# A change to a kernel

A Trainium2 kernel in raw Bass. Each change is traced through the code before it is run; then its result is given, and at the end why.

## The inputs

The reference program's inputs, by name, type and shape:

~~~text
L0_attn_u: float32 [1, 1024, 256]
L0_attn_in_proj_w: float32 [1288, 256]
L0_attn_out_proj_w: float32 [256, 512]
L0_attn_D: float32 [8]
L0_attn_dt_bias: float32 [8]
L0_attn_A_log: float32 [8]
L0_attn_bnorm_w: float32 [128]
L0_attn_cnorm_w: float32 [128]
L0_attn_ln_w: float32 [256]
L0_attn_ln_b: float32 [256]
L0_ffn_gate_w: float32 [64, 256]
L0_ffn_wg: float32 [64, 256, 96]
L0_ffn_wu: float32 [64, 256, 96]
L0_ffn_wd: float32 [64, 96, 256]
L0_c: float32 [1, 256]
L0_wmod: float32 [256, 1536]
L1_attn_wq_comp: float32 [256, 64]
L1_attn_wq_up: float32 [64, 2048]
L1_attn_wk: float32 [256, 128]
L1_attn_wv: float32 [256, 128]
L1_attn_q_norm_w: float32 [128]
L1_attn_k_norm_w: float32 [128]
L1_attn_sink_logit: float32 [16]
L1_attn_out_w1: float32 [4, 512, 256]
L1_attn_out_w2: float32 [1024, 256]
L1_ffn_gate_W_packed: int32 [2048, 128]
L1_ffn_gate_scales: float32 [2048, 8]
L1_ffn_up_W_packed: int32 [2048, 128]
L1_ffn_up_scales: float32 [2048, 8]
L1_ffn_down_W_packed: int32 [256, 1024]
L1_ffn_down_scales: float32 [256, 64]
L1_c: float32 [1, 256]
L1_wmod: float32 [256, 1536]
~~~

## The kernel

This version passes the check below. Parts that the changes do not touch are left out, as marked.

~~~python
import numpy as np
import concourse.bass as bass
from concourse import mybir
from contextlib import ExitStack
ARENA = 53100
def adaln_two_layers(nc, x_in, w_in, w_out, gate_w, wgu, wd, wmod, ccol, cols, rows, sinks, rope, consts,
                     wqc, wqup, wkv, w1, w2, gpk, upk, dpk, gsc, usc, dsc, out):
    f32, bf16, i16, i32, u32, f16 = (mybir.dt.float32, mybir.dt.bfloat16, mybir.dt.int16, mybir.dt.int32,
                                     mybir.dt.uint32, mybir.dt.float16)
    ALU = mybir.AluOpType
    ACT = mybir.ActivationFunctionType
    AX = mybir.AxisListType.X
    P = 128
    T = x_in.shape[0] // P
    DM = x_in.shape[1]
    KC = DM // P
    DI, H, HD, N = 512, 8, 64, 128
# ... lines 18 to 23 left out
    with ctx:
        def sem(name):
            return ctx.enter_context(nc.semaphore(name))
        with nc.sbuf_tensor("arena", [P, ARENA], f32) as arena:
            pass
        bank = [ctx.enter_context(nc.psum_tensor(f"bank{i}", [P, 512], f32)) for i in range(8)]
        def at(offset, *dims, parts=P):
            n = int(np.prod(dims))
            assert offset + n <= ARENA, (offset, dims)
            v = arena[0:parts, offset:offset + n]
            if len(dims) == 2:
                v = v.rearrange("p (a b) -> p a b", b=dims[1])
            elif len(dims) == 3:
                v = v.rearrange("p (a b c) -> p a b c", b=dims[1], c=dims[2])
            return v
# ... lines 39 to 44 left out
        mod = [at(4096, 6, DM), at(5632, 6, DM)]
# ... lines 46 to 69 left out
        A0 = 10560
        uT = at(A0, KC, T * P)
        zx = at(A0 + 2048, T, 2 * DI)
        zs, xs = zx[:, :, 0:DI], zx[:, :, DI:2 * DI]
        bc = at(A0 + 10240, T, 2 * N + H)
        state = at(A0 + 12352, 2, DI)
        w_in_s = at(A0 + 13376, KC, w_in.shape[2])
        w_out_s = at(A0 + 15952, 4, DM)
        cT = at(A0 + 16976, T, P)
        bT = at(A0 + 18000, T, P)
        bn = at(A0 + 19024, T, P)
        gate_s = at(A0 + 20048, KC, E)
        un = at(A0 + 20176, T, DM)
        Lm = at(A0 + 22224, 2, H * P)
        yT = at(A0 + 26320, 2, DI)
        un_y, yo_s = at(A0 + 20176, 2, DI), at(A0 + 21200, DI)
        junk = at(A0 + 28368, 2, P)
        dt = [at(A0 + 28624 + 64 * i, T * H) for i in range(4)]
        wmod_s = at(A0 + 22224, 2, KC, 6 * DM)
        scb = at(A0 + 12352, 4, P)
        A1 = A0 + 28880
        ss = at(A1, T, 2)
        rbc = at(A1 + 16, T * 2)
        dA = at(A1 + 32, T, H)
# ... lines 94 to 100 stand in the diff
        xdec = [at(XB + 4096 + 512 * t if t < 5 else A0 + 24272 + 512 * (t - 5), DI) for t in range(T - 1)]
        ld_x_wq, ld_con, ld_mod, ld_mod_rest, ld_small, ld_c_w12, ld_cols_wqup, ld_win, ld_wout, ld_gate = map(
            sem, ["ld_x_wq", "ld_con", "ld_mod", "ld_mod_rest", "ld_small", "ld_c_w12", "ld_cols_wqup", "ld_win", "ld_wout", "ld_gate"])
        zero_set, xin_zeroed = sem("zero_set"), sem("xin_zeroed")
        dve_chain, act_chain, pool_chain = sem("dve_chain"), sem("act_chain"), sem("pool_chain")
# ... lines 106 to 111 stand in the diff
        z_ready, xs_ready, bc_ready = map(sem, ["z_ready", "xs_ready", "bc_ready"])
        dt_abs, dt_log, dA_ready, cs_mm, decs_in, decs_ready = map(
            sem, ["dt_abs", "dt_log", "dA_ready", "cs_mm", "decs_in", "decs_ready"])
        rbc_ready, bcn_ready, bcT_mm, bcT_ready = map(sem, ["rbc_ready", "bcn_ready", "bcT_mm", "bcT_ready"])
        csrow_mm, G_mm, L_ready, M_ready = map(sem, ["csrow_mm", "G_mm", "L_ready", "M_ready"])
        xD_ready, xh_ready, xdec_ready, Yd_mm, Yo_mm, yo_ready, st_mm, state_ready, y_ready = map(
            sem, ["xD_ready", "xh_ready", "xdec_ready", "Yd_mm", "Yo_mm", "yo_ready", "st_mm", "state_ready", "y_ready"])
        yT_mm, yT_ready, o_mm, x1_ready = map(sem, ["yT_mm", "yT_ready", "o_mm", "x1_ready"])
        NS = 13
        PAIR = 4 * KC * FI + 2 * DM
        slot_at = [X0 + PAIR * (i + 1) if i < 3 else A0 + PAIR * (i - 3) if i < 6 else X0 if i == 6 else A0 + PAIR * (i - 4) for i in range(NS)]
        wgu_s = [at(o, 2, 2 * KC * FI) for o in slot_at]
        wd_s = [at(o + 4 * KC * FI, 2, DM, parts=FI) for o in slot_at]
        NX = 4
        xg = [at(XB + 5120 + 512 * i, 2, DM) for i in range(2)] + [at(XB + 512 * i, 2, DM) for i in range(2)]
        xgT = [at(XB + 1024 + 512 * i, 4, P) for i in range(2)]
        sg = [at(XB + 2048 + 256 * i, 2, FI) for i in range(2)]
        hid = [at(XB + 2560 + 256 * i, 2, FI) for i in range(2)]
        hidT = [at(XB + 3072 + 256 * i, 2 * P, parts=FI) for i in range(2)]
        ob = [at(XB + 3584 + 512 * i, 2, DM) for i in range(3)]
        NG = E // 4
        h2T = [at(A0 + 28368 + 256 * i, KC, P) for i in range(2)]
        R0 = A0 + 13376
        prob, slotv, wvalid, eqk = (at(R0 + 512 * i, T, E) for i in range(4))
        rest = at(R0 + 2048, E)
        mask_b, run_b = (at(A0 + 27904 + 256 * i, 256).bitcast(bf16).rearrange("p (a b) -> p a b", b=E) for i in range(2))
        top8 = at(A0 + 27344, T, TOPK)
        rmax, rsum = at(A0 + 27408, T), at(A0 + 27416, T)
# ... lines 140 to 151 left out
        gath = [at(A0 + 2048 * i, TOPK, DM) for i in range(2)]
        tmp2 = at(A0 + 11008, DM)
        B0 = A0 + 11520
# ... lines 155 to 159 left out
        D0 = A0 + 23808
# ... lines 161 to 168 left out
        w12_s = at(A0 + 4096, NH, DM)
        w2_s = at(A0 + 8192, 8, DM)
        wqc_s, wkv_s = at(A0 + 10240, KC, 2 * QD), at(A0 + 10496, KC, 2 * P)
# ... lines 172 to 180 left out
        aT = [at(X0 + 9472, NH, P), at(A0 + 8192, NH, P)]
# ... lines 182 to 204 left out
        places = [(A0 + 2048 * i, "gu_hi") for i in range(4)] + [(A0 + 8192, None)] + [(B0 + 2048 * i, "low") for i in range(6)] + [
# ... lines 206 to 209 left out
        gap = ctx.enter_context(nc.sbuf_tensor("gap", [P, A0], f32))
# ... lines 211 to 220 left out
        gu_hi = [at(A0 + 512 * i, 2, 2, P) for i in range(NT)]
# ... lines 222 to 228 left out
        def _(sp):
# ... lines 230 to 232 left out
            sp.dma_start(wmod_s[:, 0, :, 0:2 * DM], thirds[:, 0, :, 0:2 * DM]).then_inc(ld_mod, 16)
# ... lines 234 to 237 left out
            sp.dma_start(wmod_s[:, 0, :, 2 * DM:], thirds[:, 0, :, 2 * DM:]).then_inc(ld_mod_rest, 16)
            sp.dma_start(wmod_s[:, 1], thirds[:, 1]).then_inc(ld_mod_rest, 16)
# ... lines 240 to 294 left out
            for t in range(T):
                sp.wait_ge(fin_ready, t + 1)
                sp.dma_start(out[t * P:(t + 1) * P, :], x[:, t, :]).then_inc(out_stored, 16)
            sp.wait_ge(out_stored, 16 * T)
        @block.gpsimd
        def _(pool):
            pool.memset(zero, 0.0).then_inc(zero_set, 1)
            for v, value in ((ones, 1.0), (eps5, 1e-5), (eps6, 1e-6), (one_c, 1.0)):
                pool.memset(v, value).then_inc(pool_consts, 1)
            pool.memset(ones_b, 1.0).then_inc(pool_consts, 1)
            pool.wait_ge(ld_con, 16)
            pool.tensor_copy(ident_b, ident).then_inc(pool_consts, 1)
            pool.tensor_copy(strict_b, tri_strict).then_inc(pool_consts, 1)
            for b, m in ((mask_ssd_b, mask_ssd), (mask_first_b, mask_first), (mask_win_b, mask_win)):
                pool.tensor_copy(b.rearrange("p (r c) -> p r c", c=P), under(m, 4)).then_inc(pool_consts, 1)
            def by_head(v):
                return v.rearrange("p (a b) -> p a b", b=HD)
            pool.wait_ge(ld_small, 64)
            for t in range(T):
# ... lines 314 to 319 stand in the diff
            pool.wait_ge(ld_wout, 16)
            pool.tensor_tensor(w_out_s, w_out_s, under(mod[0][:, 2, :], 4), ALU.mult).then_inc(wout_ready, 1)
            pool.wait_ge(un_ready, T)
            for t in range(T):
                pool.tensor_tensor(h[:, t, :], h[:, t, :], mod[0][:, 2, :], ALU.mult).then_inc(pool_chain, 1)
                pool.wait_ge(pool_chain, t + 1)
                pool.tensor_tensor(x[:, t, :], x[:, t, :], h[:, t, :], ALU.add).then_inc(xh_ready, 1)
            pool.wait_ge(xin_zeroed, 16)
            for t in range(T):
                pool.wait_ge(slots_ready, t + 1)
                for k in range(TOPK):
                    pool.indirect_dma_start(xin, bass.IndirectOffsetOnAxis(scatter8[:, t, k:k + 1], 0), h[:, t, :], None,
                                            bounds_check=SLOTS - 1, oob_is_err=False).then_inc(scattered, 16)
            def load_rows(g):
                if g >= NX:
                    pool.wait_ge(xgT_mm, g - NX + 1)
                pool.dma_start(xg[g % NX], xin[4 * CAP * g:4 * CAP * (g + 1), :].rearrange("(q p) c -> p q c", p=P))\
                    .then_inc(xg_loaded[g % NX], 16)
            pool.wait_ge(scattered, 16 * T * TOPK)
# ... lines 339 to 379 left out
            for i in range(NT):
                pool.wait_ge(w_hi_ready, i + 1)
                cols = slice(i * P, (i + 1) * P)
                for a, w in enumerate((wg_s, wu_s)):
                    for j in range(2):
                        pool.tensor_tensor(rounded(w[:, j, cols]), w[:, j, cols], rounded(gu_hi[i][:, a, j]), ALU.subtract)
                pool.tensor_tensor(rounded(wdn_s[:, i, :]), wdn_s[:, i, :], rounded(dn_hi[i]), ALU.subtract).then_inc(w_split, 1)
        @block.scalar
        def _(act):
            chained = [0]
            def link(ins):
                chained[0] += 1
                ins.then_inc(act_chain, 1)
                act.wait_ge(act_chain, chained[0])
            def rsqrt(o, i, scale, eps, done):
                link(act.activation(o, i, ACT.Ln, bias=eps, scale=scale))
                act.activation(o, o, ACT.Exp, scale=-0.5).then_inc(done, 1)
            act.preload_act_table_set("natural_log_exp_and_others")
            act.wait_ge(ld_c_w12, 16)
# ... lines 399 to 405 stand in the diff
            copy_mod(0)
            act.wait_ge(ld_cols_wqup, 16)
            for s in range(T + 2):
                if s < T:
                    act.wait_ge(var_ready, 1 + s + 1)
                    rsqrt(rstd[1][:, s:s + 1], mv[1][:, s, 1:2], 1.0, eps5, rstd_ready)
                if 1 <= s <= T:
                    t = s - 1
                    act.wait_ge(rowsT_mm, t + 1)
                    for j in range(KC):
                        act.activation(uT[:, j, t * P:(t + 1) * P], bank[6 + t % 2][:, j * P:(j + 1) * P], ACT.Identity,
                                       scale=cols_s[:, j:j + 1], bias=cols_s[:, 2 + j:3 + j]).then_inc(rowsT_ready, 1)
                if s >= 2:
                    t = s - 2
                    act.wait_ge(proj_bc, t + 1)
                    if t >= 1:
                        act.wait_ge(bc_ready, t)
                    act.activation(bc[:, t, :], bank[t % 2][:, 0:2 * N + H], ACT.Copy)
                    for j in range(2):
                        ins = act.activation(junk[:, j, :], bank[t % 2][:, j * N:(j + 1) * N], ACT.Square,
                                             accum_out=ss[:, t, j:j + 1])
# ... lines 427 to 434 stand in the diff
            act.wait_ge(dt_abs, 1)
# ... lines 436 to 441 stand in the diff
            act.activation(dec, dec, ACT.Exp).then_inc(decs_ready, 1)
            def decay_matrices(t):
                act.wait_ge(csrow_mm, t + 1)
                if t >= 2:
                    act.wait_ge(Yd_mm, t - 1)
                for i in range(H):
                    ins = act.activation(Lm[:, t % 2, i * P:(i + 1) * P], bank[i // 4][:, (i % 4) * P:(i % 4 + 1) * P],
# ... lines 449 to 459 stand in the diff
            for s in range(T + 2):
                if 0 <= s - 2:
                    t = s - 2
                    act.wait_ge(rowsT_mm, T + t + 1)
                    if t >= 2:
                        act.wait_ge(logits_mm, t - 1)
                    for j in range(KC):
                        act.activation(h2T[t % 2][:, j, :], bank[6][:, j * P:(j + 1) * P], ACT.Identity,
                                       scale=h2_cols[:, KC + j:KC + j + 1], bias=h2_cols[:, j:j + 1]).then_inc(rowsT_ready, 1)
                if s + 1 < T:
                    decay_matrices(s + 1)
                if 0 <= s - 2:
                    act.wait_ge(lmax_ready, s - 1)
                    act.activation(prob[:, s - 2, :], prob[:, s - 2, :], ACT.Exp).then_inc(exp_ready, 1)
                if 1 <= s < T:
                    act.wait_ge(Yo_mm, s)
                    if s >= 2:
                        act.wait_ge(y_ready, s)
                    for i in range(H):
                        ins = act.activation(yo_s[:, i * HD:(i + 1) * HD], bank[4][:, i * HD:(i + 1) * HD], ACT.Copy, scale=ecs[:, s, i:i + 1])
                    ins.then_inc(yo_ready, 1)
                if 0 <= s - 1 < T:
# ... lines 482 to 485 left out
                    act.activation(yT[:, t % 2, :], bank[6][:, :], ACT.Copy).then_inc(yT_ready, 1)
# ... lines 487 to 499 left out
            def copy_hidden(g):
# ... lines 501 to 503 left out
                act.activation(hidT[g % 2], bank[4 + g % 2][0:FI, 0:2 * P], ACT.Copy).then_inc(hidT_ready, 1)
            def copy_out(g):
# ... lines 506 to 508 left out
                act.activation(ob[g % 3].rearrange("p a b -> p (a b)"), bank[6 + g % 2][:, :], ACT.Copy).then_inc(ob_ready, 1)
            copy_rows(0)
            for g in range(NG + 1):
# ... lines 512 to 515 left out
                if g < NG:
# ... lines 517 to 520 left out
                    act.activation(sg[g % 2], gate, ACT.Silu).then_inc(sg_ready, 1)
# ... lines 522 to 525 left out
            for q in range(NH // 2):
                act.wait_ge(w12_mm, q + 1)
                act.activation(w12_s[:, 2 * q:2 * q + 2, :].rearrange("p a b -> p (a b)"), bank[q % 4][:, :], ACT.Copy).then_inc(w12_ready, 1)
# ... lines 529 to 538 left out
            def rows_T(t):
                act.wait_ge(rowsT_mm, 2 * T + t + 1)
                act.activation(hT[:, :, WIN + t * P:WIN + (t + 1) * P], bank[2][:, 0:DM].rearrange("p (a b) -> p a b", b=P),
                               ACT.Copy).then_inc(rowsT_ready, 1)
            def copy_narrow(t):
# ... lines 544 to 546 left out
                act.activation(qcT, bank[0][:, 0:P], ACT.Copy).then_inc(qcT_ready, 1)
            def keys(t):
# ... lines 549 to 557 left out
                act.activation(qk[:, NH, :], o, ACT.Copy, scale=rk).then_inc(k_copied, 1)
            def copy_queries_0(t):
# ... lines 560 to 564 left out
                act.activation(qk[:, 0:4, :].rearrange("p a b -> p (a b)"), bank[7][:, :], ACT.Copy).then_inc(q_copied, 1)
            def copy_queries_T_0(t):
# ... lines 567 to 569 left out
                act.activation(qT[:, :, 0:4, :].rearrange("p s a b -> p a s b"),
                               bank[7][:, :].rearrange("p (a s b) -> p a s b", a=4, s=2), ACT.Copy).then_inc(qT_ready, 1)
            def copy_queries_1(t):
# ... lines 573 to 577 left out
                act.activation(qk[:, 4:8, :].rearrange("p a b -> p (a b)"), bank[2][:, :], ACT.Copy).then_inc(q_copied, 1)
            def copy_queries_T_1(t):
# ... lines 580 to 582 left out
                act.activation(qT[:, :, 4:8, :].rearrange("p s a b -> p a s b"),
                               bank[1][:, :].rearrange("p (a s b) -> p a s b", a=4, s=2), ACT.Copy).then_inc(qT_ready, 1)
            def copy_queries_2(t):
# ... lines 586 to 588 left out
                act.activation(qk[:, 8:12, :].rearrange("p a b -> p (a b)"), bank[5][:, :], ACT.Copy).then_inc(q_copied, 1)
            def copy_queries_T_2(t):
# ... lines 591 to 593 left out
                act.activation(qT[:, :, 8:12, :].rearrange("p s a b -> p a s b"),
                               bank[3][:, :].rearrange("p (a s b) -> p a s b", a=4, s=2), ACT.Copy).then_inc(qT_ready, 1)
            def copy_queries_3(t):
# ... lines 597 to 599 left out
                act.activation(qk[:, 12:16, :].rearrange("p a b -> p (a b)"), bank[3][:, :], ACT.Copy).then_inc(q_copied, 1)
            def copy_queries_T_3(t):
# ... lines 602 to 604 left out
                act.activation(qT[:, :, 12:16, :].rearrange("p s a b -> p a s b"),
                               bank[6][:, :].rearrange("p (a s b) -> p a s b", a=4, s=2), ACT.Copy).then_inc(qT_ready, 1)
            def copy_keys_T(t):
                act.wait_ge(qT_mm, 5 * t + 1)
                act.activation(kT[:, WIN + t * P:WIN + (t + 1) * P], bank[3][:, 0:P], ACT.Copy, scale=wqk).then_inc(qT_ready, 1)
# ... lines 610 to 617 left out
            def copy_scales(t):
# ... lines 619 to 621 left out
                act.activation(rx[t % 2], bank[7][:, 0:2 * PR], ACT.Copy).then_inc(rx_ready, 1)
            def values(t):
# ... lines 624 to 627 left out
                act.activation(Vw[(2 * t + 1) % 4], o[:, P:2 * P], ACT.Copy)
                act.activation(Vw[(2 * t) % 4], o[:, 2 * P:3 * P], ACT.Copy).then_inc(v_ready, 1)
# ... lines 630 to 638 left out
            def copy_probs_T_a(t):
# ... lines 640 to 642 left out
                act.activation(PT[:, 0:4, :].rearrange("p a b -> p (a b)"), bank[0][:, :], ACT.Copy)
                act.activation(PT[:, 4:8, :].rearrange("p a b -> p (a b)"), bank[1][:, :], ACT.Copy).then_inc(PT_ready, 1)
            def copy_attended_a(t):
# ... lines 646 to 648 left out
                for i, o in enumerate((bank[7], bank[0])):
                    ins = act.activation(aT[t % 2][:, 8 * i:8 * i + 8, 0:64], o[:, :].rearrange("p (a b) -> p a b", b=64), ACT.Copy)
# ... lines 651 to 660 left out
            def copy_probs_T_b(t):
                act.wait_ge(PT_mm, 2 * t + 2)
                act.wait_ge(av_mm, 2 * t + 1)
                act.activation(PT[:, 0:4, :].rearrange("p a b -> p (a b)"), bank[2][:, :], ACT.Copy)
                act.activation(PT[:, 4:8, :].rearrange("p a b -> p (a b)"), bank[5][:, :], ACT.Copy).then_inc(PT_ready, 1)
            def copy_attended_b(t):
# ... lines 667 to 669 left out
                for i, o in enumerate((bank[0], bank[2])):
                    ins = act.activation(aT[t % 2][:, 8 * i:8 * i + 8, 64:128], o[:, :].rearrange("p (a b) -> p a b", b=64), ACT.Copy)
                ins.then_inc(av_ready, 1)
            def copy_mlp_rows_T(t):
                act.wait_ge(h4T_mm, t + 1)
                act.wait_ge(kv_mm, min(t + 2, T))
                act.activation(hT[:, :, WIN + t * P:WIN + (t + 1) * P], bank[5][:, 0:DM].rearrange("p (a b) -> p a b", b=P),
                               ACT.Copy).then_inc(h4T_ready, 1)
# ... lines 678 to 730 left out
            for n in range(2 * NT):
# ... lines 732 to 735 left out
                if n == 1:
                    act.wait_ge(h4T_mm, T)
                    act.activation(hT[:, :, WIN + (T - 1) * P:WIN + T * P], bank[4][:, 0:DM].rearrange("p (a b) -> p a b", b=P),
                                   ACT.Copy).then_inc(h4T_ready, 1)
        @block.vector
        def _(dve):
            chained = [0]
            def link(ins):
                chained[0] += 1
                ins.then_inc(dve_chain, 1)
                dve.wait_ge(dve_chain, chained[0])
# ... lines 747 to 752 left out
            link(dve.tensor_scalar(silu_t, silu_t, 1.0, None, ALU.add))
            link(dve.reciprocal(silu_t, silu_t))
            link(dve.tensor_tensor(silu_c, silu_t, ccol_s, ALU.mult))
            dve.tensor_copy(scb, over(silu_c, P)).then_inc(silu_ready, 1)
            dve.wait_ge(ld_x_wq, 16)
            for t in range(T):
                ins = moments(x[:, t, :], t, mv[0])
            ins.then_inc(var_ready, 1)
            dve.wait_ge(mod_copied, 1)
            link(dve.tensor_scalar(mod[0][:, 1, :], mod[0][:, 1, :], 1.0, None, ALU.add))
            dve.wait_ge(rstd_ready, 1)
            for t in range(T + 1):
                if t < T:
                    link(normed(h[:, t, :], x[:, t, :], t, mv[0], rstd[0]))
                    link(dve.tensor_tensor(h[:, t, :], h[:, t, :], mod[0][:, 1, :], ALU.mult))
                    link(dve.tensor_tensor(h[:, t, :], h[:, t, :], mod[0][:, 0, :], ALU.add))
                    moments(h[:, t, :], t, mv[1]).then_inc(var_ready, 1)
                if t >= 1:
                    dve.wait_ge(rstd_ready, 1 + t)
                    normed(un[:, t - 1, :], h[:, t - 1, :], t - 1, mv[1], rstd[1]).then_inc(un_ready, 1)
            dve.wait_ge(ld_small, 64)
            dve.wait_ge(ld_cols_wqup, 16)
# ... lines 775 to 793 stand in the diff
            dve.scalar_tensor_tensor(dt[1], dt[0], -1.0, dt[0], ALU.mult, ALU.min).then_inc(dt_abs, 1)
            link(dve.tensor_scalar(dt[0], dt[0], 0.0, None, ALU.max))
            dve.wait_ge(dt_log, 2)
            link(dve.tensor_tensor(dt[3], dt[0], dt[2], ALU.add))
            dve.scalar_tensor_tensor(dA, dtv[3], -1.0, under(nA, T), ALU.mult, ALU.mult).then_inc(dA_ready, 1)
            dve.wait_ge(rbc_ready, 1)
            def bc_norms(t):
                dve.tensor_scalar(bn[:, t, :], bc[:, t, 0:N], rbc[:, 2 * t:2 * t + 1], None, ALU.mult).then_inc(bcn_ready, 1)
                dve.tensor_scalar(bc[:, t, N:2 * N], bc[:, t, N:2 * N], rbc[:, 2 * t + 1:2 * t + 2], None,
                                  ALU.mult).then_inc(bcn_ready, 1)
            bc_norms(0)
            bc_norms(1)
            dve.wait_ge(cs_mm, 1)
            cs, tot = bank[4][:, 0:T * H], bank[4][:, T * H:2 * T * H]
            flat = lambda v: v.rearrange("p a b -> p (a b)")
            link(dve.tensor_scalar(flat(ncs), cs, -1.0, None, ALU.mult))
            dve.tensor_tensor(flat(dec), flat(ncs), tot, ALU.add).then_inc(decs_in, 1)
            for t in range(2, T):
                bc_norms(t)
            for q in range(T // 2):
                dve.wait_ge(bcT_mm, q + 1)
# ... lines 815 to 820 stand in the diff
                dve.wait_ge(L_ready, t + 1)
                dve.wait_ge(G_mm, t + 1)
                dve.tensor_tensor(M, M, under(bank[2][:, 0:P], H), ALU.mult).then_inc(M_ready, 1)
            def state_after(s):
                dve.wait_ge(st_mm, s + 1)
                new = state[:, (s + 1) % 2, :]
                if s == 0:
                    dve.tensor_copy(new, bank[5][:, :]).then_inc(state_ready, 1)
                else:
                    link(dve.tensor_tensor(hd(new), hd(state[:, s % 2, :]), over(etot[:, s, :], HD), ALU.mult))
                    dve.tensor_tensor(new, new, bank[5][:, :], ALU.add).then_inc(state_ready, 1)
            def less_maximum(t):
                logit = bank[6][:, 2 * P:2 * P + E]
                dve.wait_ge(logits_mm, t + 1)
                link(dve.tensor_reduce(rmax[:, t:t + 1], logit, AX, ALU.max))
                dve.tensor_scalar(prob[:, t, :], logit, rmax[:, t:t + 1], None, ALU.subtract).then_inc(lmax_ready, 1)
            def choose(t):
                dve.wait_ge(exp_ready, t + 1)
                link(dve.max(top8[:, t, :], prob[:, t, :]))
                link(dve.match_replace(rest, top8[:, t, :], prob[:, t, :], -1.0))
                if t >= 1:
                    dve.tensor_tensor(run_b[:, t, :], run_b[:, t - 1, :], mask_b[:, t - 1, :], ALU.add)
                dve.tensor_scalar(mask_b[:, t, :], rest, 0.0, None, ALU.is_lt).then_inc(mask_ready, 1)
            def place_rows(t):
# ... lines 845 to 852 left out
                dve.tensor_scalar(scatter8[:, t, :], slot8[:, t, :], -1.0, NOWHERE, ALU.mult, ALU.add).then_inc(slots_ready, 1)
# ... lines 854 to 858 left out
            for s in range(T + 2):
# ... lines 860 to 867 left out
                if s < T:
                    dve.wait_ge(Yd_mm, s + 1)
                    if s >= 1:
                        dve.wait_ge(yo_ready, s)
                        y = un_y[:, s % 2, :]
                        link(dve.tensor_tensor(y, yo_s, bank[3][:, :], ALU.add))
                        dve.tensor_tensor(zs[:, s, :], zs[:, s, :], y, ALU.mult).then_inc(y_ready, 1)
                    else:
                        dve.tensor_tensor(zs[:, s, :], zs[:, s, :], bank[3][:, :], ALU.mult).then_inc(y_ready, 1)
                if 0 <= s - 1 < T:
# ... lines 878 to 880 left out
                    dve.tensor_tensor(x[:, t, :], x[:, t, :], bank[7][:, 0:DM], ALU.add).then_inc(x1_ready, 1)
# ... lines 882 to 890 left out
            link(dve.tensor_reduce(rsum, eqk, AX, ALU.add))
# ... lines 892 to 894 left out
            link(dve.tensor_scalar(eqk[:, :, 0:TOPK], slot8, -1.0, NOWHERE, ALU.mult, ALU.add))
            link(dve.tensor_scalar(gather8, eqk[:, :, 0:TOPK], float(SLOTS - 1), None, ALU.min))
            for k in range(TOPK):
                link(dve.tensor_tensor(eqk, slotv, over(slot8[:, :, k], E), ALU.is_equal))
                link(dve.tensor_tensor(eqk, eqk, wvalid, ALU.mult))
                ins = dve.tensor_reduce(w8[:, :, k], eqk, AX, ALU.add)
# ... lines 901 to 940 left out
            def combine(t):
# ... lines 942 to 944 left out
                for k in range(1, TOPK):
                    link(dve.scalar_tensor_tensor(g[:, 0, :], g[:, k, :], w8[:, t, k:k + 1], g[:, 0, :], ALU.mult, ALU.add))
                link(dve.tensor_tensor(g[:, 1, :], g[:, 0, :], mod[0][:, 5, :], ALU.mult))
                dve.tensor_tensor(x[:, t, :], x[:, t, :], g[:, 1, :], ALU.add).then_inc(x2_ready, 1)
                dve.wait_ge(x2_ready, t + 1)
            def shift_scale(dst, t, m, mean_var, rs):
                link(dve.tensor_scalar(dst, x[:, t, :], mean_var[:, 0:1], rs, ALU.subtract, ALU.mult))
                link(dve.tensor_tensor(dst, dst, mod[1][:, m + 1, :], ALU.mult))
                return dve.tensor_tensor(dst, dst, mod[1][:, m, :], ALU.add)
# ... lines 954 to 962 left out
            def residual(t):
                dve.wait_ge(out_mm, t + 1)
                link(dve.tensor_tensor(tmp2, bank[4][:, 0:DM], mod[1][:, 2, :], ALU.mult))
                link(dve.tensor_tensor(x[:, t, :], x[:, t, :], tmp2, ALU.add))
# ... lines 967 to 973 left out
            def square_sums(t):
# ... lines 975 to 978 left out
                dve.tensor_reduce(ssq[:, 0:8], tmp[:, 0:8, :], AX, ALU.add)
                dve.tensor_reduce(ssq[:, 8:NH], tmp[:, 8:NH, :], AX, ALU.add).then_inc(ssq_ready, 1)
# ... lines 981 to 987 left out
            def rotated(t):
# ... lines 989 to 991 left out
                dve.tensor_tensor(qk[:, :, 32:64], tmp[:, :, 64:96], tmp[:, :, 96:128], ALU.add).then_inc(rope_dve, 1)
            def maxima_a(t):
# ... lines 994 to 1004 left out
                dve.tensor_tensor(e, sinks_s, m, ALU.add).then_inc(mx_ready, 1)
            def over_sums_a(t):
                dve.wait_ge(p_ready, 2 * t + 1)
                link(dve.tensor_tensor(den[0], den[0], es[0], ALU.add))
                link(dve.reciprocal(den[0], den[0]))
                dve.tensor_tensor(Pb[0], Pb[0], over(den[0], P), ALU.mult).then_inc(pn_ready, 1)
            def maxima_b(t):
# ... lines 1012 to 1022 left out
                dve.tensor_tensor(e, sinks_s, m, ALU.add).then_inc(mx_ready, 1)
            def over_sums_b(t):
                dve.wait_ge(p_ready, 2 * t + 2)
                link(dve.tensor_tensor(den[1], den[1], es[1], ALU.add))
# ... lines 1027 to 1071 left out
            for n in range(2 * NT):
                dve.wait_ge(gl_ready, n + 1)
                if n >= 3:
                    dve.wait_ge(dn_mm, n - 2)
                link(dve.tensor_tensor(it[n % 3], gl[n % 3], bank[2 * (n % 3) + 1][:, :], ALU.mult))
                link(high(it_hi[n % 3], it[n % 3]))
                dve.tensor_tensor(rounded(it[n % 3]), it[n % 3], rounded(it_hi[n % 3]), ALU.subtract).then_inc(it_ready, 1)
                if n + 3 < NT:
                    weights_high(n + 3)
                if n == 8:
                    split_rows(4, 4)
                if n % NT == NT - 1:
                    half = n // NT
                    dve.wait_ge(dn_mm, n + 1)
                    for i in range(4):
                        t = 4 * half + i
                        if t >= 1:
                            dve.wait_ge(fin_ready, t)
                        link(dve.tensor_tensor(tmp2, bank[6 + i // 2][:, (i % 2) * DM:(i % 2 + 1) * DM], mod[1][:, 5, :], ALU.mult))
                        dve.tensor_tensor(x[:, t, :], x[:, t, :], tmp2, ALU.add).then_inc(fin_ready, 1)
        @block.tensor
        def _(pe):
# ... lines 1094 to 1103 stand in the diff
                for j in range(KC):
                    ins = mm(o[:, 0:hi - lo], uT[:, j, t * P:(t + 1) * P], w_in_s[:, j, lo:hi], start=j == 0, stop=j == KC - 1)
                ins.then_inc(done, 1)
            pe.wait_ge(silu_ready, 1)
            pe.wait_ge(ld_mod, 16)
            modulation(0)
            pe.wait_ge(ld_con, 16)
            for s in range(T + 1):
                if s < T:
                    pe.wait_ge(un_ready, s + 1)
                    if s >= 2:
                        pe.wait_ge(rowsT_ready, 2 * (s - 1))
                    for j in range(KC):
                        ins = pe.transpose(bank[6 + s % 2][:, j * P:(j + 1) * P], un[:, s, j * P:(j + 1) * P], ident)
                    ins.then_inc(rowsT_mm, 1)
                if s >= 1:
                    t = s - 1
                    if t == 0:
                        pe.wait_ge(ld_win, 16)
                    pe.wait_ge(rowsT_ready, 2 * (t + 1))
                    if t >= 2:
                        pe.wait_ge(bc_ready, t - 1)
# ... lines 1126 to 1141 stand in the diff
            mm(bank[4][:, 0:T * H], tri, dAf)
            mm(bank[4][:, T * H:2 * T * H], ones, dAf).then_inc(cs_mm, 1)
            def cs_rows(t):
                if t >= 1:
                    pe.wait_ge(L_ready, t)
                for i in range(H):
                    mm(bank[i // 4][:, (i % 4) * P:(i % 4 + 1) * P], dA[:, t, i:i + 1].to_broadcast([P, P]), tri,
                       start=i % 4 == 0, stop=False, skip_group_check=True)
                for i in range(2):
# ... lines 1151 to 1156 stand in the diff
                    pe.wait_ge(bcT_ready, q)
                for i in range(2):
# ... lines 1159 to 1167 stand in the diff
            pe.wait_ge(mod_rest_ready, 1)
            for i, row in enumerate((3, 4)):
                for j in range(KC):
                    ins = pe.transpose(bank[4][:, (2 * i + j) * P:(2 * i + j + 1) * P], mod[0][:, row, j * P:(j + 1) * P], ident)
            ins.then_inc(cols_mm, 1)
            for s in range(T + 2):
                if s + 1 < T:
                    cs_rows(s + 1)
                if 0 <= s - 2:
                    t = s - 2
                    pe.wait_ge(h2_ready, t + 1)
                    pe.wait_ge(yT_ready, t + 1)
                    for j in range(KC):
                        ins = pe.transpose(bank[6][:, j * P:(j + 1) * P], h[:, t, j * P:(j + 1) * P], ident)
                    ins.then_inc(rowsT_mm, 1)
                if s + 1 < T:
                    pe.wait_ge(M_ready, s + 1)
                    mm(bank[2][:, 0:P], bT[:, s + 1, :], cT[:, s + 1, :]).then_inc(G_mm, 1)
                if s < T:
                    if s == 0:
                        pe.wait_ge(z_ready, T)
                    if s < T - 1:
# ... lines 1190 to 1194 left out
                        mm(bank[5][:, :], bn[:, s, :], xdec[s]).then_inc(st_mm, 1)
                    if s >= 1:
# ... lines 1197 to 1199 left out
                        mm(bank[4][:, :], cT[:, s, :], state[:, s % 2, :]).then_inc(Yo_mm, 1)
                if 0 <= s - 2:
# ... lines 1202 to 1204 left out
                    pe.wait_ge(rowsT_ready, 2 * T + 2 * t + 2)
                    for j in range(KC):
                        ins = mm(bank[6][:, 2 * P:2 * P + E], h2T[t % 2][:, j, :], gate_s[:, j, :], start=j == 0, stop=j == KC - 1)
                    ins.then_inc(logits_mm, 1)
                if s < T:
# ... lines 1210 to 1212 left out
                    mm(bank[3][:, :], ident, xD[s], start=True, stop=False, skip_group_check=True)
                if 0 <= s - 1 < T:
# ... lines 1215 to 1218 left out
                    for j in range(4):
                        ins = pe.transpose(bank[6][:, j * P:(j + 1) * P], zs[:, t, j * P:(j + 1) * P], ident)
                    ins.then_inc(yT_mm, 1)
                if s < T:
                    pe.wait_ge(M_ready, s + 1)
                    for i in range(H):
                        ins = mm(bank[3][:, i * HD:(i + 1) * HD], Lm[:, s % 2, i * P:(i + 1) * P], xs[:, s, i * HD:(i + 1) * HD],
                                 start=False, stop=True, skip_group_check=True)
                    ins.then_inc(Yd_mm, 1)
                if 0 <= s - 1 < T:
# ... lines 1229 to 1234 left out
                    for j in range(4):
                        ins = mm(bank[7][:, 0:DM], yT[:, t % 2, j * P:(j + 1) * P], w_out_s[:, j, :], start=j == 0, stop=j == 3)
                    ins.then_inc(o_mm, 1)
                if 0 <= s - 2:
# ... lines 1239 to 1243 left out
                    mm(bank[5][:, 0:E], strict_b, mask_b[:, t, :], stop=False)
                    mm(bank[5][:, 0:E], ones_b, run_b[:, t, :], start=False).then_inc(pos_mm, 1)
# ... lines 1246 to 1253 left out
            def gate_up(g):
# ... lines 1255 to 1257 left out
                for i in range(2):
                    q = 2 * g + i
                    pe.wait_ge(w_loaded[q % NS], 32 * (q // NS + 1))
                    for j in range(KC):
                        for e in range(2):
                            w = wgu_s[q % NS][:, e, :].rearrange("p (a j f) -> p a j f", a=2, j=KC)
                            ins = mm(bank[2 + g % 2][64 * e:64 * e + CAP, 2 * FI * i:2 * FI * (i + 1)],
# ... lines 1265 to 1273 left out
            def down(g):
# ... lines 1275 to 1277 left out
                for i in range(2):
                    for e in range(2):
                        ins = mm(bank[6 + g % 2][64 * e:64 * e + CAP, i * DM:(i + 1) * DM],
# ... lines 1281 to 1296 left out
            for i in range(NH):
                if i % 2 == 0 and i >= 8:
                    pe.wait_ge(w12_ready, i // 2 - 3)
                for j in range(2):
                    ins = mm(bank[(i // 2) % 4][:, (i % 2) * DM:(i % 2 + 1) * DM], w12_s[:, i, j * P:(j + 1) * P],
# ... lines 1302 to 1312 left out
            def queries_narrow(t):
                pe.wait_ge(rowsT_ready, 4 * T + t + 1)
# ... lines 1315 to 1318 left out
                for j in range(KC):
                    ins = mm(bank[0][:, 0:P], wqc_s[:, j, :], hT[:, j, WIN + t * P:WIN + (t + 1) * P], start=j == 0, stop=j == KC - 1)
                ins.then_inc(qcT_mm, 1)
            def keys_values(t):
                pe.wait_ge(rowsT_ready, 4 * T + t + 1)
# ... lines 1324 to 1326 left out
                for j in range(KC):
                    mm(o[:, 0:2 * P], hT[:, j, WIN + t * P:WIN + (t + 1) * P], wkv_s[:, j, :], start=j == 0, stop=j == KC - 1)
                for j in range(KC):
                    ins = mm(o[:, 2 * P:3 * P], hT[:, j, t * P:(t + 1) * P], wkv_s[:, j, P:2 * P], start=j == 0, stop=j == KC - 1)
                ins.then_inc(kv_mm, 1)
            def queries_01(t):
# ... lines 1333 to 1337 left out
                pe.wait_ge(rowsT_ready, 4 * T + t + 1)
                mm(bank[7][:, :], qcT[0:64, :], wqup_s[0:64, 0:512])
                mm(bank[2][:, :], qcT[64:128, :], wqup_s[64:128, 0:512]).then_inc(q_mm, 1)
            def queries_23(t):
# ... lines 1342 to 1348 left out
                mm(bank[5][:, :], qcT[0:64, :], wqup_s[0:64, 512:1024])
                mm(bank[3][:, :], qcT[64:128, :], wqup_s[64:128, 512:1024]).then_inc(q_mm, 1)
# ... lines 1351 to 1390 left out
            def scores_a(t):
# ... lines 1392 to 1396 left out
                for i, o in enumerate((bank[0], bank[1])):
                    mm(o[:, :], ident_b, mask_first_b if t == 0 else mask_win_b, start=True, stop=False, skip_group_check=True)
                    for j in range(4):
                        p = 4 * i + j
                        ins = mm(o[:, j * P:(j + 1) * P], qT[:, 0, 2 * p:2 * p + 2, :].rearrange("p a b -> p (a b)"), keys,
# ... lines 1402 to 1411 left out
            def attend_a(t):
# ... lines 1413 to 1416 left out
                for i, o in enumerate((bank[7], bank[0])):
                    ins = mm(o[:, :], Vw[(2 * t + 0) % 4], PT[:, 4 * i:4 * i + 4, :])
                ins.then_inc(av_mm, 1)
            def scores_b(t):
# ... lines 1421 to 1425 left out
                for i, o in enumerate((bank[3], bank[6])):
                    mm(o[:, :], ident_b, mask_win_b, start=True, stop=False, skip_group_check=True)
                    for j in range(4):
                        p = 4 * i + j
                        ins = mm(o[:, j * P:(j + 1) * P], qT[:, 1, 2 * p:2 * p + 2, :].rearrange("p a b -> p (a b)"), keys,
                                 start=False, stop=True, skip_group_check=True)
                ins.then_inc(s_mm, 1)
            def probs_T_b(t):
# ... lines 1434 to 1439 left out
                pe.wait_ge(rowsT_ready, 4 * T + min(t + 3, T))
# ... lines 1441 to 1444 left out
            def attend_b(t):
# ... lines 1446 to 1449 left out
                for i, o in enumerate((bank[0], bank[2])):
                    ins = mm(o[:, :], Vw[(2 * t + 1) % 4], PT[:, 4 * i:4 * i + 4, :])
                ins.then_inc(av_mm, 1)
            def scales_to_scores(t):
                pe.wait_ge(rq_ready, t + 1)
                pe.wait_ge(qT_ready, 5 * t + 3)
                for i in range(2):
                    for par in range(2):
                        ins = mm(bank[7][64 * par:64 * par + 64, PR * i:PR * (i + 1)], ident[:, 64 * i:64 * i + 64], rq[:, par:NH:2])
                ins.then_inc(rx_mm, 1)
            def project_out_a(t):
# ... lines 1461 to 1463 left out
                for i in range(0, 5):
                    mm(bank[4][:, 0:DM], aT[t % 2][:, i, :], w12_s[:, i, :], start=i == 0, stop=i == NH - 1, skip_group_check=True)
            def project_out_b(t):
                pe.wait_ge(av_ready, 2 * t + 2)
                for i in range(5, 11):
                    mm(bank[4][:, 0:DM], aT[t % 2][:, i, :], w12_s[:, i, :], start=i == 0, stop=i == NH - 1, skip_group_check=True)
            def project_out_c(t):
# ... lines 1471 to 1473 left out
                for i in range(11, 16):
                    ins = mm(bank[4][:, 0:DM], aT[t % 2][:, i, :], w12_s[:, i, :], start=i == 0, stop=i == NH - 1, skip_group_check=True)
# ... lines 1476 to 1534 left out
            def mlp_down(n):
# ... lines 1536 to 1539 left out
                for j in range(4):
                    hi, lo = (v[n % 3][:, j * P:(j + 1) * P] for v in (it_hi, it))
                    for k, (l, r) in enumerate(((hi, dn_hi[i]), (hi, wdn_s[:, i, :]), (lo, dn_hi[i]))):
                        ins = mm(bank[6 + j // 2][:, (j % 2) * DM:(j % 2 + 1) * DM], rounded(l), rounded(r),
                                 start=i == 0 and j % 2 == 0 and k == 0, stop=i == NT - 1 and k == 2, skip_group_check=True)
                ins.then_inc(dn_mm, 1)
            for n in range(2 * NT):
# ... lines 1547 to 1560 left out
                for a, w in enumerate((wg_s, wu_s)):
                    for j in range(2):
                        hi, lo = gu_hi[i][:, a, j, :], w[:, j, i * P:(i + 1) * P]
                        xhi, xlo = h4_hi[half][:, j, :], hT[:, j, toks]
                        for k, (l, r) in enumerate(((hi, xhi), (hi, xlo), (lo, xhi))):
                            ins = mm(bank[2 * (n % 3) + a][:, :], rounded(l), rounded(r), start=j == 0 and k == 0,
# ... lines 1567 to 1627 left out
~~~

## The check

Each version is built for the chip and then run in the instruction-level simulator with its race detector on. The run must end, and the outputs must be finite and agree with the reference within bounds. A version can fail by a data race, a semaphore race, a deadlock, NaN or inf, wrong values, a read of memory that it has not written, or a refusal by the build. The simulator fills memory that was never written with NaN and refuses most reads of bytes that still belong to an earlier tile.

## Change 1, to the kernel above

~~~diff
--- before.py
+++ after.py
@@ -94,7 +94,7 @@
         ncs, ecs, dec, etot = (at(A1 + 96 + 64 * i, T, H) for i in range(4))
         nA = at(A1 + 352, H)
         zero = at(A1 + 360, 1024)
-        gabs = at(A0 + 16976, 4, DM)
+        gabs = at(A0 + 21712, 2, DM)
         X0 = A1 + 1392
         XB = X0 + 5120
         xD = [at(XB + 512 * t, DI) for t in range(T)]
@@ -106,6 +106,7 @@
         pool_consts = sem("pool_consts")
         exp_c, silu_ready, mod_mm, mod_copied, = map(sem, ["exp_c", "silu_ready", "mod_mm", "mod_copied"])
         mod_rest_ready = sem("mod_rest_ready")
+        MOD_BANK, Z_BANK = (4, 5, 6, 7, 5, 6), (3, 7, 5, 6)
         var_ready, rstd_ready = sem("var_ready"), sem("rstd_ready")
         un_ready, rowsT_mm, rowsT_ready = sem("un_ready"), sem("rowsT_mm"), sem("rowsT_ready")
         proj_z, proj_x, proj_bc = sem("proj_z"), sem("proj_x"), sem("proj_bc")
@@ -314,6 +315,8 @@
                 pool.wait_ge(xs_ready, t + 1)
                 pool.tensor_tensor(by_head(xD[t]), by_head(xs[:, t, :]), over(rows_s[:, 0:H], HD), ALU.mult).then_inc(xD_ready, 1)
             pool.wait_ge(decs_ready, 3)
+            pool.wait_ge(bcn_ready, 2 * T)
+            pool.wait_ge(mod_mm, 6)
             for t in range(T - 1):
                 pool.tensor_tensor(by_head(xdec[t]), by_head(xs[:, t, :]), over(dec[:, t, :], HD), ALU.mult).then_inc(xdec_ready, 1)
             pool.wait_ge(mod_rest_ready, 1)
@@ -399,7 +402,7 @@
             act.activation(silu_t, ccol_s, ACT.Exp, scale=-1.0).then_inc(exp_c, 1)
             def copy_mod(n):
                 act.wait_ge(mod_mm, n + 1)
-                act.activation(at(4096 + 512 * n, 512), bank[4 + n % 2][:, :], ACT.Copy).then_inc(mod_copied, 1)
+                act.activation(at(4096 + 512 * n, 512), bank[MOD_BANK[n]][:, :], ACT.Copy).then_inc(mod_copied, 1)
             act.wait_ge(pool_consts, 4)
             act.wait_ge(var_ready, 1)
             rsqrt(rstd[0], mv[0][:, :, 1], 1.0, eps5, rstd_ready)
@@ -427,8 +430,6 @@
                     ins.then_inc(bc_ready, 1)
                     act.wait_ge(proj_x, t + 1)
                     act.activation(xs[:, t, :], bank[2 + t % 2][:, :], ACT.Copy).then_inc(xs_ready, 1)
-                if 4 <= s < 9:
-                    copy_mod(s - 3)
             act.wait_ge(bc_ready, T)
             act.wait_ge(ld_small, 64)
             act.activation(nA, rows_s[:, 16:24], ACT.Exp).then_inc(dt_log, 1)
@@ -436,6 +437,7 @@
             link(act.activation(dt[2], dt[1], ACT.Exp))
             act.activation(dt[2], dt[2], ACT.Ln, bias=1.0).then_inc(dt_log, 1)
             rsqrt(rbc, ss.rearrange("p a b -> p (a b)"), 1.0 / N, eps5, rbc_ready)
+            copy_mod(1)
             act.wait_ge(decs_in, 1)
             act.activation(ecs.rearrange("p a b -> p (a b)"), bank[4][:, 0:T * H], ACT.Exp).then_inc(decs_ready, 1)
             act.activation(etot.rearrange("p a b -> p (a b)"), bank[4][:, T * H:2 * T * H], ACT.Exp).then_inc(decs_ready, 1)
@@ -449,11 +451,13 @@
                                          ACT.Exp, bias=ncs[:, t, i:i + 1])
                 ins.then_inc(L_ready, 1)
             decay_matrices(0)
+            for n in range(2, 6):
+                copy_mod(n)
             act.wait_ge(L_ready, 1)
             act.preload_act_table_set("silu_and_others")
             for t in range(T):
                 act.wait_ge(proj_z, t + 1)
-                act.activation(zs[:, t, :], bank[(6, 7, 5, 3)[t % 4]][:, :], ACT.Silu).then_inc(z_ready, 1)
+                act.activation(zs[:, t, :], bank[Z_BANK[t % 4]][:, :], ACT.Silu).then_inc(z_ready, 1)
             act.wait_ge(z_ready, T)
             act.preload_act_table_set("natural_log_exp_and_others")
             act.wait_ge(decs_ready, 3)
@@ -775,19 +779,6 @@
             link(dve.tensor_tensor(wbc, cols_s[:, 4:5], cols_s[:, 5:6], ALU.mult))
             link(dve.tensor_tensor(wqk, cols_s[:, 6:7], cols_s[:, 7:8], ALU.mult))
             link(dve.tensor_scalar(wqk, wqk, 1.0 / float(np.sqrt(128.0)), None, ALU.mult))
-            dve.wait_ge(mod_copied, 6)
-            for i in range(2):
-                for j in (1, 4):
-                    if i or j == 4:
-                        dve.tensor_scalar(mod[i][:, j, :], mod[i][:, j, :], 1.0, None, ALU.add)
-                    g, a = mod[i][:, j + 1, :], gabs[:, 2 * i + j // 4, :]
-                    link(dve.scalar_tensor_tensor(a, g, -1.0, g, ALU.mult, ALU.max))
-                    link(dve.tensor_scalar(a, a, 0.25, None, ALU.max))
-                    link(dve.tensor_scalar(g, g, 0.0, 2.0, ALU.is_ge, ALU.mult))
-                    ins = dve.scalar_tensor_tensor(g, g, -1.0, a, ALU.add, ALU.mult)
-                    if i == 0 or j == 1:
-                        link(ins)
-            ins.then_inc(mod_rest_ready, 1)
             dve.wait_ge(bc_ready, T)
             dtv = [d.rearrange("p (a b) -> p a b", b=H) for d in dt]
             link(dve.tensor_tensor(dtv[0], bc[:, :, 2 * N:], under(rows_s[:, 8:16], T), ALU.add))
@@ -815,6 +806,20 @@
                 both = bank[2][:, :].rearrange("p (t a b) -> p a t b", a=2, b=P)
                 dve.tensor_copy(bT[:, 2 * q:2 * q + 2, :], both[:, 0])
                 dve.tensor_scalar(cT[:, 2 * q:2 * q + 2, :], both[:, 1], wbc, None, ALU.mult).then_inc(bcT_ready, 1)
+            dve.wait_ge(mod_copied, 6)
+            for i in range(2):
+                for j in (1, 4):
+                    if i or j == 4:
+                        dve.tensor_scalar(mod[i][:, j, :], mod[i][:, j, :], 1.0, None, ALU.add)
+                    g, a = mod[i][:, j + 1, :], gabs[:, j // 4, :]
+                    link(dve.scalar_tensor_tensor(a, g, -1.0, g, ALU.mult, ALU.max))
+                    link(dve.tensor_scalar(a, a, 0.25, None, ALU.max))
+                    link(dve.tensor_scalar(g, g, 0.0, 2.0, ALU.is_ge, ALU.mult))
+                    ins = dve.scalar_tensor_tensor(g, g, -1.0, a, ALU.add, ALU.mult)
+                    if j == 4:
+                        ins.then_inc(mod_rest_ready, 1)
+                    else:
+                        link(ins)
             hd = lambda v: v.rearrange("p (a b) -> p a b", b=HD)
             def make_M(t):
                 M = Lm[:, t % 2, :].rearrange("p (a b) -> p a b", b=P)
@@ -1094,10 +1099,10 @@
             def mm(o, lhsT, rhs, start=True, stop=True, **kw):
                 return pe.matmul(o, lhsT, rhs, start=start, stop=stop, **kw)
             def modulation(n):
-                if n >= 2:
-                    pe.wait_ge(mod_copied, n - 1)
+                if n >= 4:
+                    pe.wait_ge(mod_copied, n - 2)
                 for j in range(KC):
-                    ins = mm(bank[4 + n % 2][:, :], scb[:, 2 * (n // 3) + j, :], wmod_s[:, n // 3, j, (n % 3) * 512:(n % 3 + 1) * 512],
+                    ins = mm(bank[MOD_BANK[n]][:, :], scb[:, 2 * (n // 3) + j, :], wmod_s[:, n // 3, j, (n % 3) * 512:(n % 3 + 1) * 512],
                              start=j == 0, stop=j == KC - 1)
                 ins.then_inc(mod_mm, 1)
             def project(t, o, lo, hi, done):
@@ -1126,16 +1131,8 @@
                         pe.wait_ge(xs_ready, t - 1)
                     project(t, bank[t % 2], 2 * DI, 2 * DI + 2 * N + H, proj_bc)
                     project(t, bank[2 + t % 2], DI, 2 * DI, proj_x)
-                if 3 <= s < 8:
-                    if s == 3:
-                        pe.wait_ge(ld_mod_rest, 32)
-                    modulation(s - 2)
-            pe.wait_ge(rowsT_ready, 2 * T)
-            pe.wait_ge(mod_copied, 6)
-            for t in range(4):
-                if t == 3:
-                    pe.wait_ge(xs_ready, T)
-                project(t, bank[(6, 7, 5, 3)[t]], 0, DI, proj_z)
+            pe.wait_ge(ld_mod_rest, 32)
+            modulation(1)
             pe.wait_ge(dA_ready, 1)
             pe.wait_ge(pool_consts, 10)
             dAf = dA.rearrange("p a b -> p (a b)")
@@ -1151,6 +1148,9 @@
                     ins = mm(bank[i][:, :], ident_b, mask_ssd_b, start=False, stop=True, skip_group_check=True)
                 ins.then_inc(csrow_mm, 1)
             cs_rows(0)
+            pe.wait_ge(rowsT_ready, 2 * T)
+            modulation(2)
+            pe.wait_ge(xs_ready, T)
             for q in range(T // 2):
                 pe.wait_ge(bcn_ready, 4 * q + 4)
                 if q >= 1:
@@ -1159,9 +1159,14 @@
                     pe.transpose(bank[2][:, 2 * i * P:(2 * i + 1) * P], bn[:, 2 * q + i, :], ident)
                     ins = pe.transpose(bank[2][:, (2 * i + 1) * P:(2 * i + 2) * P], bc[:, 2 * q + i, N:2 * N], ident)
                 ins.then_inc(bcT_mm, 1)
-                t = 4 + q
-                pe.wait_ge(z_ready, t - 3)
-                project(t, bank[(6, 7, 5, 3)[q]], 0, DI, proj_z)
+                if q < 3:
+                    modulation(3 + q)
+            for t in range(T):
+                if 1 <= t < 4:
+                    pe.wait_ge(mod_copied, 3 + t)
+                if t >= 4:
+                    pe.wait_ge(z_ready, t - 3)
+                project(t, bank[Z_BANK[t % 4]], 0, DI, proj_z)
             pe.wait_ge(bcT_ready, T // 2)
             mm(bank[2][:, 0:P], bT[:, 0, :], cT[:, 0, :]).then_inc(G_mm, 1)
             pe.wait_ge(decs_ready, 3)
~~~

### Trace

1. Hunks in order.
   - `gabs` moves from A0+16976 (4 rows) to A0+21712 (2 rows).
   - `MOD_BANK` = (4,5,6,7,5,6) and `Z_BANK` = (3,7,5,6) are new.
   - Pool gains waits on `bcn_ready` 2T and `mod_mm` 6 before the `xdec` writes.
   - ACT: `copy_mod` reads `MOD_BANK[n]`. Its copies 1..5 leave the projection loop: copy 1 goes after `rbc`, copies 2..5 after `decay_matrices(0)`. The z copies use `Z_BANK`.
   - DVE: the modulation block moves behind the bcT loop. `gabs` is indexed by `j // 4`, and `mod_rest_ready` is raised twice.
   - PE: `modulation(n)` waits `mod_copied` n-2 from n = 4. `modulation(1)` follows the projection loop, 2 follows `cs_rows(0)`, and 3..5 sit in the q loop. All z projections follow that loop.

2. Sizes: T = 8, P = 128, DI = 512, N = 128, H = 8. `mod` spans 4096 to 5632 in 6 rows, so DM = 256 and KC = 2. `gabs` is A0+21712..22224. `un` is A0+20176..22224, so `gabs` covers rows 6 and 7 of `un`. `un_y` ends at 21200, `yo_s` at 21712, and `wmod_s` begins at 22224. Can `gabs` be written while PE still transposes `un`? DVE writes it after `mod_copied` 6, which follows `mod_mm` 6. That increment is on a PE matmul behind every `un` transpose, and the Trainium skill's TensorE page states that matmuls complete in program order. Closed, with no visible neighbour touched.

3. `wmod_s` is A0+22224..28368. Half 0 has j=0 at 22224..23760 and j=1 at 23760..25296; half 1 is 25296..28368. `Lm` is 22224..24272, with `Lm[0]` = 22224..23248. Does `decay_matrices(0)` overwrite weights that late modulations need?
   - n=1 reads columns 512..1024: 22736..23248 (inside `Lm[0]`) and 24272..24784. PE issues it before `cs_rows(0)`, and ACT waits `csrow_mm` 1, so these reads are over.
   - n=2 reads columns 1024..1536: 23248..23760 and 24784..25296. It runs after `cs_rows(0)`, possibly beside ACT's writes, but starts exactly where `Lm[0]` ends.
   - n=3..5 read from 25296 on.
   - `Lm[1]` (23248..24272) is first written by `decay_matrices(1)`, which ACT issues after `copy_mod(5)` and `z_ready` T.

   Disjoint or ordered in every case.

4. `xdec[5]` and `xdec[6]` are A0+24272..25296, on the j=1 columns of n=1 and n=2. Pool now has `pool.wait_ge(mod_mm, 6)` before writing, so every read is over. PE waited `ld_mod_rest` 32 first, so the DMA write is ordered too. `bcn_ready` reaches 16 = 2T from eight `bc_norms` calls with two increments each, and none of them needs anything of Pool after its constants, which Pool issues before this wait. No hang there.

5. `scb` (A0+12352..12864) overlays `state[0]`, and n=3..5 now read it later. `state_after(0)` writes `state[1]`. `state[0]` comes at s=1 behind `st_mm` 2, a matmul far behind `modulation(5)` on PE. Closed.

6. Banks 4 and 5. n=0 uses bank 4. The `cs` matmuls reuse it after `dA_ready`; DVE raises that after its own `dve.wait_ge(mod_copied, 1)`, so copy 0 is over. n=1 uses bank 5, where the printed lines of this phase have no earlier writer. n=4 reuses bank 5 after `mod_copied` 2, meaning copies 0 and 1. The order holds.

7. Banks 6 and 7. n=2 (bank 6) follows `rowsT_ready` 16, which is all 8×2 copies out of banks 6 and 7. n=3 (bank 7) needs the same wait, already passed. n=5 (bank 6) waits `mod_copied` 3, meaning copy 2. The counts match the banks.

8. Banks 0 to 3. `cs_rows(0)` writes banks 0 and 1 after `dA_ready`, which is behind DVE's `bc_ready` T. `xs_ready` T precedes the first bcT transpose into bank 2 and also frees bank 3. For q ≥ 1 `bcT_ready` q guards bank 2.

9. z projections.
   - t=0: bank 3, free since `xs_ready` T.
   - t=1: bank 7 after `mod_copied` 4, copy 3 of bank 7.
   - t=2: bank 5 after 5, copy 4 of bank 5.
   - t=3: bank 6 after 6, copy 5 of bank 6.
   - t=4: bank 3 after `z_ready` 1; t=7: bank 6 after `z_ready` 4.

   ACT reads `Z_BANK[t % 4]`, the same tuple. Bank 3 is next used in the main loop, behind `pe.wait_ge(z_ready, T)`. Bank 2 for G waits `bcT_ready` 4. No collision.

10. Is there a wait cycle?
    - ACT's projection loop no longer needs modulation.
    - `copy_mod(1)` needs `mod_mm` 2, issued right after PE's loop; PE's wait there is only on a DMA.
    - `decs_in` comes from DVE after `cs_mm`; `cs_mm` needs `dA_ready`, and that needs ACT's `dt_log`, which ACT issues before `copy_mod(1)`.
    - `decay_matrices(0)` needs `csrow_mm` 1, issued before `modulation(2)`.
    - n=4 needs copy 1, and n=5 needs copy 2, which waits only on `mod_mm` 3.
    - DVE's bcT loop waits only on `bcT_mm`; its `mod_copied` 6 wait stands after the loop. PE's q=3 needs `bcT_ready` 3, raised before that wait.
    - PE's t ≥ 4 needs `z_ready`. ACT gives it after copies 2..5 and `L_ready`, with no DVE wait.
    - DVE's `make_M(0)` waits `G_mm`, behind the z projections, which do not need DVE then.

    No cycle in the printed lines.

11. DVE block. (0,1) writes `gabs[0]` and its last operation is linked. (0,4) uses `gabs[1]` and raises `mod_rest_ready` to 1 without a link. (1,1) uses `gabs[0]` and other `mod` rows. (1,4) rewrites `gabs[1]`, last read at (0,4); linked instructions stand between, and the Trainium skill describes VectorE as a strict FIFO. Each read after write of `a` and `g` inside an iteration is linked. The final unlinked operation writes `mod[1]` row 5, whose visible reader is the very late residual code with many chain waits before it. The hazards close.

12. Does `mod_rest_ready` ≥ 1 now come too early? At value 1 all of `mod[0]` is done: row 2 at (0,1), row 4's add and row 5 at (0,4). Pool's consumer reads `mod[0][:, 2, :]`, and PE's transposes read rows 3 and 4. Row 3 comes from copy 1, before `mod_copied` 6. The printed waiters need nothing of `mod[1]`. Both increments come from one queue, so a wait for 1 is met by one known increment.

13. Removing DVE's early `mod_copied` 6 wait lets `dt`, `bc_norms`, `bT` and `cT` start sooner. Their regions (A0+28624.., bn 19024.., cT/bT 16976..19024) do not touch `wmod_s`, and `gabs` has left `cT`. The z projections now read `uT` and `w_in_s` later. Printed overwriters of `w_in_s` are `prob` and its kin in the main loop, behind `z_ready` T. The loads that reuse `uT` are in left-out sync lines, so their waits are not visible.

14. Operands: the new PSUM reads are ACT copies from whole banks into SBUF, Pool gets no PSUM operand, and the arena does not grow. Nothing is refused.

15. Forecast: no fault was found. The riskiest access is `modulation(2)` reading `wmod_s` beside `decay_matrices(0)` writing `Lm[0]`. It closes because the column slice `(n % 3) * 512` starts at A0+23248, where `Lm[0]` ends; Pool's side closes by `pool.wait_ge(mod_mm, 6)`. The remaining risk is the unseen sync loads. A pass is expected.

Verdict before the run: it passes the check (chance of passing: 87 in 100).

### Result

The version passed the check. It also gave the right result on a Trainium2 chip.

## Why change 1 passed

A near version failed with a data race:

~~~text
RaceCondition: Single-core race (core 0)
WRITE(arena) without proper synchronization with prior op READ(arena) which is PE instruction #66, but this WRITE is only synchronized with PE instructions through #54.
Prior Instruction I-4590 :  PE Matmult out=[dt.float32@bank6_set:[[512, 128], [1, 512]]] in=[dt.float32@arena_set+35344:[[53100, 128], [1, 512]], dt.float32@arena_set+23040:[[53100, 128], [1, 128]]] start_tensor_calc=False stop_tensor_calc=True tile_size=(128, 128) tile_position=(0, 0)  update:S[mod_mm]++1
[cut]
~~~

From that version to this one:

~~~diff
--- before.py
+++ after.py
@@ -95,5 +95,5 @@
         nA = at(A1 + 352, H)
         zero = at(A1 + 360, 1024)
-        gabs = at(A0 + 16976, 4, DM)
+        gabs = at(A0 + 21712, 2, DM)
         X0 = A1 + 1392
         XB = X0 + 5120
@@ -317,4 +317,5 @@
             pool.wait_ge(decs_ready, 3)
             pool.wait_ge(bcn_ready, 2 * T)
+            pool.wait_ge(mod_mm, 6)
             for t in range(T - 1):
                 pool.tensor_tensor(by_head(xdec[t]), by_head(xs[:, t, :]), over(dec[:, t, :], HD), ALU.mult).then_inc(xdec_ready, 1)
@@ -811,5 +812,5 @@
                     if i or j == 4:
                         dve.tensor_scalar(mod[i][:, j, :], mod[i][:, j, :], 1.0, None, ALU.add)
-                    g, a = mod[i][:, j + 1, :], gabs[:, 2 * i + j // 4, :]
+                    g, a = mod[i][:, j + 1, :], gabs[:, j // 4, :]
                     link(dve.scalar_tensor_tensor(a, g, -1.0, g, ALU.mult, ALU.max))
                     link(dve.tensor_scalar(a, a, 0.25, None, ALU.max))
~~~

The pass depends on the memory shared by `wmod_s` and `xdec`. With A0 = 10560, `xdec[6]` occupies A0+24784 to A0+25296. Those are the j=1 columns 1024 to 1536 of half 0, which `modulation(2)` reads. The change moves that matmul behind `cs_rows(0)`, so Pool's older wait `pool.wait_ge(decs_ready, 3)` leads back only to `cs_mm`, earlier on PE. `pool.wait_ge(bcn_ready, 2 * T)` follows DVE work that leads back on PE no further than `cs_mm`, so it orders no modulation issued after that.

The line that holds is `pool.wait_ge(mod_mm, 6)`: all six increments sit on the last matmul of each modulation, and the Trainium skill's TensorE page says matmuls complete in program order.

The near version lacks that line. Its message names a read at arena 35344, which is A0+24784, into bank 6 with an update of `mod_mm`; the other operand, 23040, is A0+12480, row 1 of `scb`. That is `modulation(2)` at j=1. The printed part of the message does not name the writer, but says that it is synchronized through PE #54. The read is #66, and twelve matmuls before it (two of `modulation(2)`, ten of `cs_rows(0)`) stands the `ones` matmul that raises `cs_mm`. That is where Pool's `decs_ready` wait leads, and the `xdec[6]` write by Pool is the printed write of this phase on those columns.

The two versions differ in one more place. The near version keeps `gabs` at A0+16976 to A0+18000, which is all of `cT`, and the moved block would overwrite `cT` after the bcT loop has filled it. That range does not hold 35344, so it is not the race reported, but the version that passed needed this move as well. `xdec[5]` covers the columns of `modulation(1)`, issued before `cs_mm`, so it was already ordered. The rule, that a write must be synchronized with another engine's earlier read of the same bytes, comes from the message.

The trace in hindsight. The forecast was right. Step 4 decided it: it places `xdec[5]` and `xdec[6]` on the j=1 columns of n=1 and n=2 and closes them with `pool.wait_ge(mod_mm, 6)`, the line missing from the near version. Its columns agree with the message's offset 35344. Step 13 notes the other difference, that `gabs` has left `cT`. Step 13 left open the sync loads that reuse `uT`, which rest on left-out lines; step 11's reader of `mod[1]` row 5 was the visible one only, and step 10 covered printed lines only. The pass settles these for the simulator; the correct chip result is one further run.

To carry over. When matmuls that read a staging buffer are moved later, list every buffer laid over those columns and check that each writer's wait reaches the moved matmul's own completion, not an earlier matmul's.
